# A change to a kernel

A Trainium2 kernel in raw Bass. Each change is traced through the code before it is run; then its result is given, and at the end why.

## The inputs

From the reference program:

~~~python
kernel_name = 'mk_seq_postln_d1_jaxref_r4_65d54b'
~~~

The reference program's inputs, by name, type and shape:

~~~text
L0_attn_x: float32 [8, 512, 256]
L0_attn_w_qkv: float32 [768, 256]
L0_attn_w_ky: float32 [256, 256]
L0_attn_w_proj: float32 [256, 256]
L0_ffn_w1_w: float32 [1024, 256]
L0_ffn_w1_s: float32 [1024]
L0_ffn_w2_w: float32 [1024, 256]
L0_ffn_w2_s: float32 [1024]
L0_ffn_h1_w: float32 [1024, 1024]
L0_ffn_h1_s: float32 [1024]
L0_ffn_h2_w: float32 [1024, 1024]
L0_ffn_h2_s: float32 [1024]
L0_ffn_w3_w: float32 [256, 1024]
L0_ffn_w3_s: float32 [256]
~~~

## The kernel

This version passes the check below. Parts that the changes do not touch are left out, as marked.

~~~python
import math
from contextlib import ExitStack
import numpy as np
import concourse.bass as bass
from concourse import mybir
F32 = mybir.dt.float32
F32R = mybir.dt.float32r
I32 = mybir.dt.int32
ALU = mybir.AluOpType
ACT = mybir.ActivationFunctionType
AX = mybir.AxisListType
P = 128
BATCH, T, D = 8, 512, 256
H, HD = 16, 16
F = 1024
TI = T // P
DT = D // P
FT = F // P
HU = H // 2
PAIRS = HU // 2
UNITS = 2 * BATCH
SW = 32
QUAD = P // SW
ONE, EXP = HD, HD + 1
EPS = 1e-6
LN_EPS = 1e-5
CLIP = 15.0
FF_COLS = {}
# ... lines 29 to 32 left out
FF_TOTAL = _at
PIECE = 512
PIECES = FF_TOTAL // PIECE
STEPS = 4
LN_STEPS = 3 * TI + 1
ATT_STEPS = 4
CHUNKS = 3
BEATS = 2 * CHUNKS
LAG = BEATS + CHUNKS
CHUNK_TILES = (((0, 0),), ((0, 3), (P, 1)), ((0, 2),))
CHUNK_COLS = (512, 512, 256)
DIAGONALS = (1, 2, 1)
KEEP_FROM = (P, 0, P)
RING = 3
BANK_PAIRS = 3
FIRST_CHECK = 3
class Unit:
    def __init__(self, batch, half):
        self.batch, self.half = batch, half
        self.index = 2 * batch + half
    def shift(self, n):
        half = self.half + n
        return Unit(self.batch + half // 2, half % 2)
def reach(engine, sem, value):
    if isinstance(value, int) and value <= 0:
        return
    engine.wait_ge(sem, value)
def reach_alone(engine, sem, value, passed):
    reach(engine, sem, value)
    engine.sem_inc(passed, 1)
def attention_phase(nc, a, x1, wf, differ_sum):
    with ExitStack() as ctx:
        def sb(name, shape, dt=F32):
            return ctx.enter_context(nc.sbuf_tensor(name, shape, dt))
        def sem(name):
            return ctx.enter_context(nc.semaphore(name))
        score = ctx.enter_context(nc.psum_tensor("score_banks", [P, 2 * BANK_PAIRS, T], F32))
        acc = ctx.enter_context(nc.psum_tensor("acc_bank", [P, T], F32))
        misc = ctx.enter_context(nc.psum_tensor("misc_bank", [P, T], F32))
# ... lines 72 to 79 left out
        xq, xv = sb("xq", [P, DT, T]), sb("xv", [P, DT, T])
# ... lines 81 to 112 left out
        xq_in, xv_in, xn_in = sem("xq_in"), sem("xv_in"), sem("xn_in")
        q_ready, ky_ready, k_ready, v_ready = sem("q_ready"), sem("ky_ready"), sem("k_ready"), sem("v_ready")
        q0_made, q1_made, ky_made, k_made, v_made = sem("q0_made"), sem("q1_made"), sem("ky_made"), sem("k_made"), sem("v_made")
        y_scores, w_scores = sem("y_scores"), sem("w_scores")
        exp_done, e_clipped, e_masked, e_summed = sem("exp_done"), sem("e_clipped"), sem("e_masked"), sem("e_summed")
# ... lines 118 to 125 left out
        turned, turned_kept = sem("turned"), sem("turned_kept")
        proj_ready, res_made = sem("proj_ready"), sem("res_made")
        ln_step, root_made = sem("ln_step"), sem("root_made")
        x1_stored = sem("x1_stored")
        piece_in = [sem(f"piece_in{t}") for t in range(2)]
        piece_split, piece_compared = sem("piece_split"), sem("piece_compared")
        differ_added, wf_copied = sem("differ_added"), sem("wf_copied")
        pool_passed, sp_passed, dve_passed = sem("pool_passed"), sem("sp_passed"), sem("dve_passed")
        norm_tiles = dict(passed=dve_passed, ln_step=ln_step, root_made=root_made, res=res, stats=stats, mv=mv, var_eps=var_eps,
                          minus_half=minus_half, rstd=rstd)
        block = ctx.enter_context(nc.Block())
        def lanes(r):
            return slice(SW * r, SW * r + SW)
        def y_beat(k, t):
            return BEATS * k.index + t
        def w_beat(k, t):
            return BEATS * k.index + t - LAG
        def weights_of(k, t):
            return (k.shift(-1), t - CHUNKS) if t >= CHUNKS else (k.shift(-2), t + CHUNKS)
        def y_pair(t, i):
            return (4 * t + i) % BANK_PAIRS
        def w_pair(t, i):
            return (4 * t + 2 + i) % BANK_PAIRS
        def pair_banks(p, cols):
            return score[:, 2 * p:2 * p + 2, 0:cols]
        def landed(k, s):
            f, of = (k.index - FIRST_CHECK, s - 1) if s else (k.index - FIRST_CHECK - 1, STEPS - 1)
            return piece_in[of % 2], 32 * f + 16 * (of // 2) + 16
        def of_quad(cols, g):
            return cols.rearrange("p i (r g) -> p i r g", g=2)[:, :, :, g]
        ALL, NONE = (0, 1, 2, 3, 4, 5), ()
        def run(slot, fori):
            slot(Unit(0, 0), w=NONE, before=(False, False))
            slot(Unit(0, 1), w=(3, 4, 5), before=(True, False), x=1)
            slot(Unit(1, 0))
            slot(Unit(1, 1), x=2, divide=0, check="first")
            with fori(2, BATCH - 1) as j:
                slot(Unit(j, 0), out=j - 2, first_in_loop=True, check="mid")
                slot(Unit(j, 1), x=j + 1, divide=j - 1, norm=j - 2, check="mid")
            slot(Unit(BATCH - 1, 0), out=BATCH - 3, first_in_loop=True, check="last")
            slot(Unit(BATCH - 1, 1), project=False, divide=BATCH - 2, norm=BATCH - 3)
            slot(Unit(BATCH, 0), y=False, project=False, out=BATCH - 2)
            slot(Unit(BATCH, 1), y=False, project=False, w=(0, 1, 2), before=(False, True), divide=BATCH - 1, norm=BATCH - 2)
            slot(Unit(BATCH + 1, 0), y=False, project=False, w=NONE, before=(False, False), out=BATCH - 1)
            slot(Unit(BATCH + 1, 1), y=False, project=False, w=NONE, before=(False, False), norm=BATCH - 1)
        def sums_of(t, y, w, before):
            return before if t == 0 else (y, t - 1 in w)
        def beat_before(k, t):
            return (k, t - 1) if t else (k.shift(-1), BEATS - 1)
        @block.sync
        def _(sp):
            sp.dma_start(xq[:], a["xt"][0]).then_inc(xq_in, 16)
            for n in range(3):
                sp.dma_start(w_raw[:, :, n, :], a["w4"][:, :, n, :]).then_inc(kind_in[n], 16)
            sp.dma_start(ident[:], a["ident"]).then_inc(consts_in, 16)
            sp.dma_start(w_in[:, :, 3, :], a["w4"][:, :, 3, :]).then_inc(kind_in[3], 16)
            sp.dma_start(wp[:], a["wp"]).then_inc(consts_in, 16)
            sp.dma_start(tri[:], a["tri"]).then_inc(consts_in, 16)
            sp.dma_start(count[:], a["count"]).then_inc(consts_in, 16)
            def load_piece(k, s, check):
                n = STEPS * (k.index - FIRST_CHECK) + s
                if check != "last":
                    reach_alone(sp, piece_compared, n - 1, sp_passed)
                    reach_alone(sp, wf_copied, 16 * (n - 1), sp_passed)
                    sp.dma_start(piece[s % 2][:], a["wf"][n]).then_inc(piece_in[s % 2], 16)
                if check != "first" or s > 0:
                    reach_alone(sp, *landed(k, s), sp_passed)
                    sp.dma_start(wf[n - 1], piece[(s - 1) % 2][:]).then_inc(wf_copied, 16)
            def slot(k, y=True, x=None, out=None, norm=None, check=None, **_):
                if y and k.half == 0:
                    reach_alone(sp, k_ready, k.index, sp_passed)
                    sp.dma_start(xv[:], a["xt"][k.batch]).then_inc(xv_in, 16)
                if x is not None:
                    reach_alone(sp, q_ready, 2 * x, sp_passed)
                    sp.dma_start(xq[:], a["xt"][x]).then_inc(xq_in, 16)
                if check:
                    load_piece(k, 0, check)
                if out is not None:
                    reach_alone(sp, x1_stored, 16 * out, sp_passed)
                    sp.dma_start(res[:], a["xn"][out]).then_inc(xn_in, 16)
                if check and check != "last":
                    load_piece(k, 1, check)
                if norm is not None:
                    reach_alone(sp, ln_step, LN_STEPS * (norm + 1), sp_passed)
                    sp.dma_start(x1[norm], res[:]).then_inc(x1_stored, 16)
                if check and check != "last":
                    load_piece(k, 2, check)
                    load_piece(k, 3, check)
            run(slot, sp.Fori)
            sp.wait_ge(x1_stored, 16 * BATCH)
            sp.wait_ge(wf_copied, 16 * PIECES)
        @block.gpsimd
        def _(pool):
            for t in range(2):
                nc.gpsimd.memset(v_aug[t][:, :, :, HD:SW], 0.0)
            nc.gpsimd.memset(minus_half[:], -0.5)
            nc.gpsimd.memset(sum_exp[:], 0.0).then_inc(made_once, 1)
            pool.wait_ge(made_once, 1)
            for t in range(2):
                nc.gpsimd.memset(v_aug[t][:, :, :, ONE:ONE + 1], 1.0)
            nc.gpsimd.memset(sum_exp[:, EXP:EXP + 1], 1.0).then_inc(made_once, 1)
            def mask_e(k, t):
                reach_alone(pool, e_clipped, y_beat(k, t) + 1, pool_passed)
                n = DIAGONALS[t % CHUNKS]
                tiles = e_ring[:, t % RING, :, 0:P * n].rearrange("p h (b c) -> p h b c", b=n)
                nc.gpsimd.affine_select(out=tiles, in_=tiles, compare_op=ALU.is_ge, fill=0.0, base=0,
                                        pattern=[[0, QUAD], [0, n], [1, P]], channel_multiplier=-1).then_inc(e_masked, 1)
            def base_times(b):
                reach(pool, v_sum_copied, 2 * (b + 1))
                reach(pool, base_made, 2 * (b + 1))
                reach(pool, turned, 2 * b)
                nc.gpsimd.tensor_tensor(base_v[:].rearrange("p i h d -> p (i h) d"), v_sum[:].rearrange("p i h d -> p (i h) d"),
                                        base[:].rearrange("p i h -> p (i h)").unsqueeze(2).to_broadcast([P, TI * H, HD]),
                                        ALU.mult).then_inc(base_step, 1)
                nc.gpsimd.tensor_tensor(base_sum[:], base[:], count[:].unsqueeze(2).to_broadcast([P, TI, H]),
                                        ALU.mult).then_inc(base_step, 1)
            def slot(k, y=True, divide=None, norm=None, **_):
                for t in range(BEATS):
                    if t == 0 and divide is not None:
                        base_times(divide)
                    if y:
                        mask_e(k, t)
                    if t == 0 and norm is not None:
                        norm_root(nc, pool, norm, norm_tiles)
            run(slot, pool.Fori)
        @block.scalar
        def _(act):
            nc.scalar.preload_act_table_set("natural_log_exp_and_others")
            def natural_order(n):
                act.wait_ge(kind_in[n], 16)
                for kt in range(DT):
                    for half in range(2):
                        m = slice(P * half, P * half + P)
                        nc.scalar.copy(w_in[:, kt, n, m].rearrange("p (q r d) -> p q r d", q=PAIRS, r=2),
                                       w_raw[:, kt, n, m].rearrange("p (r d q) -> p q r d", r=2, d=HD)).then_inc(kind_made, 1)
            def q_keep(u):
                reach(act, q_ready, u.index + 1)
                reach(act, y_scores, BEATS * (u.index - 1))
                reach(act, qc_made, 2 * (u.index - 1))
                nc.scalar.mul(q[0][u.half][:], misc[:], in_quad[:, 0:1]).then_inc(q0_made, 1)
            def ky_keep(u):
                reach(act, ky_ready, u.index + 1)
                reach(act, y_scores, BEATS * (u.index - 1))
                nc.scalar.copy(ky[u.half][:], misc[:]).then_inc(ky_made, 1)
            def k_keep(u):
                reach(act, k_ready, u.index + 1)
                reach(act, w_scores, BEATS * (u.index - 1))
                nc.scalar.copy(key[u.half][:], misc[:]).then_inc(k_made, 1)
            def v_keep(u):
                reach(act, v_ready, u.index + 1)
                reach(act, w_summed, BEATS * (u.index - 1))
                reach(act, v_sum_ready, u.index - 1)
                nc.scalar.copy(v_aug[u.half][:, :, :, 0:HD],
                               misc[:].rearrange("p (i h d) -> p i h d", i=TI, h=HU)).then_inc(v_made, 1)
            def exps(k, t):
                cols = CHUNK_COLS[t % CHUNKS]
                reach(act, e_summed, y_beat(k, t) - RING + 1)
                reach(act, y_scores, y_beat(k, t) + 1)
                for i in range(2):
                    nc.scalar.activation(e_ring[:, t % RING, 2 * i:2 * i + 2, 0:cols], pair_banks(y_pair(t, i), cols),
                                         ACT.Exp).then_inc(exp_done, 1)
            def logs(k, t):
                cols = CHUNK_COLS[t % CHUNKS]
                reach(act, abs_done, 2 * w_beat(k, t) + 2)
                tiles = w_ring[:, t % RING, :, 0:cols]
                nc.scalar.activation(tiles, tiles, ACT.Ln, bias=1.0).then_inc(ln_done, 1)
            def base_make(v):
                reach(act, cols_step, 4 * v.index + 4)
                if v.half == 0:
                    reach(act, base_step, 2 * v.batch)
                nc.scalar.activation(base[:, :, HU * v.half:HU * v.half + HU], c_cols[:, :, HU:2 * HU], ACT.Ln,
                                     bias=1.0, scale=EPS).then_inc(base_made, 1)
            def v_sum_keep(v):
                reach(act, v_sum_ready, v.index + 1)
                if v.half == 0:
                    reach(act, base_step, 2 * v.batch)
                nc.scalar.copy(v_sum[:, :, HU * v.half:HU * v.half + HU, :],
                               misc[:].rearrange("p (i h d) -> p i h d", i=TI, h=HU)).then_inc(v_sum_copied, 1)
            def turn_keep(b, ct):
                reach(act, turned, 2 * b + ct + 1)
                reach(act, proj_ready, 2 * b)
                nc.scalar.copy(att_t[:, ct, :], misc[:]).then_inc(turned_kept, 1)
            def copy_sums(k, g, sums):
                if sums[0]:
                    reach(act, e_summed, y_beat(k, CHUNKS * g + CHUNKS))
                if sums[1]:
                    reach(act, w_summed, w_beat(k, CHUNKS * g + CHUNKS))
                reach(act, acc_flipped, 2 * k.index + g)
                nc.scalar.copy(acc_copy[:], acc[:]).then_inc(acc_copied, 1)
            def keep_att(k, g, aggs):
                u, m = weights_of(k, CHUNKS * g)
                if aggs:
                    reach(act, agg_kept, 2 * k.index + g + 1)
                else:
                    reach(act, acc_flipped, 2 * k.index + g + 1)
                if m == 0 and u.half == 0:
                    reach(act, att_step, ATT_STEPS * (u.batch - 1) + 2)
                sums = misc[:].rearrange("p (i r c) -> p i r c", i=TI, c=SW)
                heads = att_raw[:, :, HU * u.half:HU * u.half + HU, :].rearrange("p i (r g) c -> p i r g c", g=2)
                nc.scalar.copy(heads[:, :, :, m // CHUNKS, :], sums[:, :, :, 0:HD + 1]).then_inc(att_kept, 1)
            def piece_halve(k, s):
                n = STEPS * (k.index - FIRST_CHECK) + s - 1
                reach(act, *landed(k, s))
                reach(act, piece_compared, n)
                nc.scalar.copy(piece_hi[:], piece[(s - 1) % 2][:]).then_inc(piece_split, 1)
            def slot(k, y=True, project=True, w=ALL, before=(True, True), out=None, check=None, **_):
                for t in range(BEATS):
                    sums = sums_of(t, y, w, before)
                    if y:
                        exps(k, t)
                    if t == 0 and 3 in w:
                        v_sum_keep(k.shift(-1))
                    if t == 1 and before[1]:
                        keep_att(k.shift(-1), 1, before[0])
                    if t == 2 and 3 in w:
                        base_make(k.shift(-1))
                    if t == 4 and 0 in w:
                        keep_att(k, 0, y)
                    if t == 5 and y:
                        v_keep(k)
                    if sums[1]:
                        logs(*beat_before(k, t))
                    if t in (0, 1) and out is not None:
                        turn_keep(out, t)
                    if t == 3 and project:
                        ky_keep(k.shift(1))
                    if t == 4 and project:
                        q_keep(k.shift(1))
                    if t == 5 and y:
                        k_keep(k)
                    if t < STEPS and check and (check != "first" or t > 0) and (check != "last" or t == 0):
                        piece_halve(k, t)
                    if t == 0 and any(before):
                        copy_sums(k.shift(-1), 1, before)
                    if t == CHUNKS and (y or 0 in w):
                        copy_sums(k, 0, (y, 0 in w))
            natural_order(0)
            natural_order(2)
            act.wait_ge(quads_made, 3)
            q_keep(Unit(0, 0))
            ky_keep(Unit(0, 0))
            run(slot, act.Fori)
        @block.vector
        def _(dve):
            nc.vector.memset(differ_sum[:], 0.0).then_inc(differ_added, 1)
            def natural_order(n):
                dve.wait_ge(kind_in[n], 16)
                for kt in range(DT):
                    for half in range(2):
                        m = slice(P * half, P * half + P)
                        nc.vector.tensor_copy(w_in[:, kt, n, m].rearrange("p (q r d) -> p q r d", q=PAIRS, r=2),
                                              w_raw[:, kt, n, m].rearrange("p (r d q) -> p q r d", r=2, d=HD)).then_inc(kind_made, 1)
            def make_quads():
                dve.wait_ge(consts_in, 64)
                for g in range(2):
                    mine = ident[:].rearrange("p (r g d) -> p r g d", r=QUAD, g=2)[:, :, g, :]
                    nc.vector.tensor_reduce(in_quad[:, g:g + 1], mine, AX.XY, ALU.add).then_inc(quads_made, 1)
                dve.wait_ge(quads_made, 2)
                nc.vector.tensor_scalar(in_quad[:], in_quad[:], HD ** -0.5, None, ALU.mult).then_inc(quads_made, 1)
                dve.wait_ge(quads_made, 3)
            def make_keep():
                for at in range(0, T + P, P):
                    nc.vector.tensor_copy(keep[:, at:at + P], tri[:, min(at // (2 * P), 1), :]).then_inc(keep_made, 1)
                dve.wait_ge(keep_made, 5)
                nc.vector.tensor_scalar(keep[:], keep[:], 31, 31, ALU.logical_shift_left, ALU.arith_shift_right).then_inc(keep_made, 1)
                dve.wait_ge(keep_made, 6)
                nc.vector.tensor_scalar(keep[:], keep[:], 0x7FFFFFFF, None, ALU.bitwise_and).then_inc(keep_made, 1)
                dve.wait_ge(keep_made, 7)
            def q_keep(u):
                reach(dve, q0_made, u.index + 1)
                reach(dve, y_scores, BEATS * (u.index - 1))
                reach(dve, qc_made, 2 * (u.index - 1))
                nc.vector.tensor_scalar(q[1][u.half][:], misc[:], in_quad[:, 1:2], None, ALU.mult).then_inc(q1_made, 1)
            def clip(k, t):
                cols = CHUNK_COLS[t % CHUNKS]
                reach(dve, exp_done, 2 * y_beat(k, t) + 2)
                tiles = e_ring[:, t % RING, :, 0:cols]
                nc.vector.tensor_scalar(tiles, tiles, math.exp(CLIP), math.exp(-CLIP), ALU.min, ALU.max).then_inc(e_clipped, 1)
            def absolute(k, t):
                cols = CHUNK_COLS[t % CHUNKS]
                at = KEEP_FROM[t % CHUNKS]
                reach(dve, w_summed, w_beat(k, t) - RING + 1)
                reach(dve, w_scores, w_beat(k, t) + 1)
                for i in range(2):
                    nc.vector.tensor_tensor(w_ring[:, t % RING, 2 * i:2 * i + 2, 0:cols].bitcast(I32),
                                            pair_banks(w_pair(t, i), cols).bitcast(I32),
                                            keep[:, at:at + cols].unsqueeze(1).to_broadcast([P, 2, cols]),
                                            ALU.bitwise_and).then_inc(abs_done, 1)
            def keep_agg(k, g):
                reach(dve, acc_flipped, 2 * k.index + g + 1)
                reach(dve, base_made, k.index)
                sums = misc[:].rearrange("p (i r c) -> p i r c", i=TI, c=SW)
                nc.vector.tensor_scalar(of_quad(agg_eps[:, :, HU:2 * HU], g), sums[:, :, :, EXP], EPS, EPS,
                                        ALU.add, ALU.add).then_inc(agg_kept, 1)
            def factors(v):
                start = 4 * v.index
                reach(dve, agg_kept, 2 * (v.index + 1))
                reach(dve, spread_ready, v.index)
                nc.vector.tensor_scalar(agg_eps[:, :, 0:HU], agg_eps[:, :, HU:2 * HU], EPS, None, ALU.add).then_inc(cols_step, 1)
                reach(dve, cols_step, start + 1)
                nc.vector.reciprocal(c_cols[:], agg_eps[:]).then_inc(cols_step, 1)
                reach(dve, cols_step, start + 2)
                nc.vector.tensor_copy(c_spread[:], c_cols[:, :, 0:HU].unsqueeze(3).to_broadcast([P, TI, HU, HD])).then_inc(cols_step, 2)
            def qc_make(v):
                reach(dve, spread_ready, v.index + 1)
                reach(dve, q0_made, v.index + 1)
                reach(dve, q1_made, v.index + 1)
                reach(dve, w_scores, BEATS * (v.index - 1))
                for g in range(2):
                    nc.vector.tensor_tensor(qc[g][v.half][:], misc[:], q[g][v.half][:], ALU.mult).then_inc(qc_made, 1)
            def normalise(b):
                start = ATT_STEPS * b
                reach(dve, att_kept, 4 * (b + 1))
                reach(dve, base_step, 2 * (b + 1))
                reach(dve, turned, 2 * b)
                raw = att_raw[:].rearrange("p i h c -> p (i h) c")
                sums = base_v[:].rearrange("p i h d -> p (i h) d")
                nc.vector.scalar_tensor_tensor(out=att_den[:], in0=raw[:, :, ONE], scalar=EPS,
                                               in1=base_sum[:].rearrange("p i h -> p (i h)"),
                                               op0=ALU.add, op1=ALU.add).then_inc(att_step, 1)
                nc.vector.tensor_tensor(sums, sums, raw[:, :, 0:HD], ALU.add).then_inc(att_step, 1)
                reach(dve, att_step, start + 2)
                nc.vector.reciprocal(att_inv[:], att_den[:]).then_inc(att_step, 1)
                reach(dve, att_step, start + 3)
                nc.vector.tensor_tensor(sums, sums,
                                        att_inv[:].unsqueeze(2).to_broadcast([P, TI * H, HD]), ALU.mult).then_inc(att_step, 1)
            def residual(b, half):
                reach(dve, xn_in, 16 * (b + 1))
                reach(dve, proj_ready, 2 * b + half + 1)
                two = slice(2 * half, 2 * half + 2)
                nc.vector.tensor_tensor(res[:, two, :], misc[:].rearrange("p (i d) -> p i d", i=2), res[:, two, :],
                                        ALU.add).then_inc(res_made, 1)
            def compare_piece(k, s):
                f, of = (k.index - FIRST_CHECK, s - 1) if s else (k.index - FIRST_CHECK - 1, STEPS - 1)
                reach(dve, piece_split, STEPS * f + of + 1)
                reach(dve, differ_added, f + 1)
                nc.vector.scalar_tensor_tensor(out=piece_hi[:], in0=piece[of % 2][:], scalar=1.0, in1=piece_hi[:].bitcast(F32),
                                               op0=ALU.mult, op1=ALU.not_equal,
                                               accum_out=differ[:, of:of + 1]).then_inc(piece_compared, 1)
                if of == STEPS - 1:
                    reach(dve, piece_compared, STEPS * (f + 1))
                    nc.vector.tensor_tensor(differ_sum[:], differ_sum[:], differ[:], ALU.add).then_inc(differ_added, 1)
            def slot(k, y=True, project=True, w=ALL, before=(True, True), divide=None, out=None, norm=None, check=None, **_):
                for t in range(BEATS):
                    if t == 1 and before[0]:
                        keep_agg(k.shift(-1), 1)
                        factors(k.shift(-1))
                    if t == 2 and 3 in w:
                        qc_make(k.shift(-1))
                    if t == 3 and out is not None:
                        residual(out, 1)
                    if t == 4 and y:
                        keep_agg(k, 0)
                    if t == 1 and norm is not None:
                        norm_apply(nc, dve, norm, norm_tiles)
                    if y:
                        clip(k, t)
                    if t in w:
                        absolute(k, t)
                    if t == 2 and out is not None:
                        residual(out, 0)
                    if t == 4 and project:
                        q_keep(k.shift(1))
                    if t == 4 and out is not None:
                        reach(dve, res_made, 2 * out + 2)
                        norm_statistics(nc, dve, out, norm_tiles)
                    if t == 5 and divide is not None:
                        normalise(divide)
                    if t < STEPS and check and (check != "first" or t > 0) and (check != "last" or t == 0):
                        compare_piece(k, t)
            natural_order(1)
            make_quads()
            q_keep(Unit(0, 0))
            make_keep()
            run(slot, dve.Fori)
        @block.tensor
        def _(pe):
            misc_readers = []
            def take_misc(*readers):
                for s, count in misc_readers:
                    reach(pe, s, count)
                misc_readers[:] = readers
            def project_t(u, kind, x, done):
                m = slice(P * u.half, P * u.half + P)
                for kt in range(DT):
                    mm = nc.tensor.matmul(misc[:], w_in[:, kt, kind, m], x[:, kt, :], start=kt == 0, stop=kt == DT - 1)
                mm.then_inc(done, 1)
            def q_proj(u):
                take_misc((q0_made, u.index + 1), (q1_made, u.index + 1))
                reach(pe, xq_in, 16 * (u.batch + 1))
                project_t(u, 0, xq, q_ready)
            def ky_proj(u):
                take_misc((ky_made, u.index + 1))
                reach(pe, xq_in, 16 * (u.batch + 1))
                project_t(u, 1, xq, ky_ready)
            def k_proj(u):
                take_misc((k_made, u.index + 1))
                reach(pe, xv_in, 16 * (u.batch + 1))
                project_t(u, 2, xv, k_ready)
            def v_proj(u):
                take_misc((v_made, u.index + 1))
                reach(pe, xv_in, 16 * (u.batch + 1))
                m = slice(P * u.half, P * u.half + P)
                for i in range(TI):
                    tok = slice(P * i, P * i + P)
                    for kt in range(DT):
                        mm = nc.tensor.matmul(misc[:, tok], xv[:, kt, tok], w_in[:, kt, 3, m], start=kt == 0, stop=kt == DT - 1)
                mm.then_inc(v_ready, 1)
            def scores(t, pair, left, right):
                for at, j in CHUNK_TILES[t % CHUNKS]:
                    for r in range(QUAD):
                        mm = nc.tensor.matmul(score[:, 2 * pair(t, r // 2) + r % 2, at:at + T - P * j],
                                              left[lanes(r), P * j:P * j + P], right[lanes(r), P * j:T], start=True, stop=True)
                return mm
            def scores_y(k, t):
                n, m = y_beat(k, t), w_beat(k, t)
                reach(pe, q0_made, k.index + 1)
                reach(pe, q1_made, k.index + 1)
                reach(pe, ky_made, k.index + 1)
                reach(pe, exp_done, 2 * n)
                reach(pe, abs_done, 2 * m - 1)
                scores(t, y_pair, ky[k.half], q[t // CHUNKS][k.half]).then_inc(y_scores, 1)
            def scores_w(k, t, y):
                n, m = y_beat(k, t), w_beat(k, t)
                u, at = weights_of(k, t)
                reach(pe, k_made, u.index + 1)
                reach(pe, qc_made, 2 * u.index + 2)
                reach(pe, abs_done, 2 * m)
                reach(pe, exp_done, 2 * n + 1 if y else BEATS * UNITS * 2)
                scores(t, w_pair, key[u.half], qc[at // CHUNKS][u.half]).then_inc(w_scores, 1)
            def sum_keys(t, ring, stationary, first, last):
                for at, j in CHUNK_TILES[t % CHUNKS]:
                    for r in range(QUAD):
                        mm = nc.tensor.matmul(acc[lanes(r), P * j:T], stationary(j, r), ring[:, t % RING, r, at:at + T - P * j],
                                              start=first and t % CHUNKS == 0, stop=last and t % CHUNKS == CHUNKS - 1)
                return mm
            def sum_exps(k, t, alone):
                reach(pe, e_masked, y_beat(k, t) + 1)
                if t % CHUNKS == 0:
                    reach(pe, acc_copied, 2 * k.index + t // CHUNKS)
                sum_keys(t, e_ring, lambda j, r: sum_exp[:], True, alone).then_inc(e_summed, 1)
            def sum_weights(k, t, alone):
                u, m = weights_of(k, t)
                reach(pe, ln_done, w_beat(k, t) + 1)
                reach(pe, v_made, u.index + 1)
                if alone and t % CHUNKS == 0:
                    reach(pe, acc_copied, 2 * k.index + t // CHUNKS)
                sum_keys(t, w_ring, lambda j, r: v_aug[u.half][:, j, 2 * r + m // CHUNKS, :], alone, True).then_inc(w_summed, 1)
            def flip_sums(k, g, sums):
                n = 2 * k.index + g
                readers = []
                if sums[0]:
                    readers.append((agg_kept, n + 1))
                if sums[1]:
                    readers.append((att_kept, n - 2))
                take_misc(*readers)
                reach(pe, acc_copied, n + 1)
                for i in range(TI):
                    mm = nc.tensor.transpose(misc[:, P * i:P * i + P], acc_copy[:, P * i:P * i + P], ident[:])
                mm.then_inc(acc_flipped, 1)
            def spread_c(v):
                take_misc((qc_made, 2 * v.index + 2))
                reach(pe, cols_step, 4 * (v.index + 1))
                for i in range(TI):
                    mm = nc.tensor.transpose(misc[:, P * i:P * i + P],
                                             c_spread[:, i, :, :].rearrange("p h d -> p (h d)"), ident[:])
                mm.then_inc(spread_ready, 1)
            def sum_values(v):
                take_misc((v_sum_copied, v.index + 1))
                reach(pe, v_made, v.index + 1)
                values = v_aug[v.half][:, :, :, 0:HD]
                mm = nc.tensor.matmul(misc[:], tri[:, 0, :], values.rearrange("p i h d -> p (i h) d"), start=True, stop=False)
                for i in range(1, TI):
                    for j in range(i):
                        mm = nc.tensor.matmul(misc[:, P * i:P * i + P], tri[:, 1, :], v_aug[v.half][:, j, :, 0:HD],
                                              start=False, stop=(i == TI - 1 and j == i - 1))
                mm.then_inc(v_sum_ready, 1)
            def turn(b, ct):
                take_misc((turned_kept, 2 * b + ct + 1))
                reach(pe, att_step, ATT_STEPS * (b + 1))
                for i in range(TI):
                    mm = nc.tensor.transpose(misc[:, P * i:P * i + P], att[:, i, P * ct:P * ct + P], ident[:])
                mm.then_inc(turned, 1)
            def project_out(b, half):
                take_misc((res_made, 2 * b + half + 1))
                reach(pe, turned_kept, 2 * (b + 1))
                for i2 in range(2):
                    i = 2 * half + i2
                    tok = slice(P * i, P * i + P)
                    for ct in range(DT):
                        mm = nc.tensor.matmul(misc[:, D * i2:D * i2 + D], att_t[:, ct, tok], wp[:, ct, :],
                                              start=ct == 0, stop=ct == DT - 1)
                mm.then_inc(proj_ready, 1)
            def slot(k, y=True, project=True, w=ALL, before=(True, True), out=None, first_in_loop=False, **_):
                if first_in_loop:
                    misc_readers[:] = [(k_made, k.index)]
                for t in range(BEATS):
                    sums = sums_of(t, y, w, before)
                    last = beat_before(k, t)
                    if y:
                        scores_y(k, t)
                    if t == 0 and 3 in w:
                        sum_values(k.shift(-1))
                    if t == 1 and any(before):
                        flip_sums(k.shift(-1), 1, before)
                    if t == 2 and 3 in w:
                        spread_c(k.shift(-1))
                    if t == 3 and out is not None:
                        project_out(out, 1)
                    if t == 4 and (y or 0 in w):
                        flip_sums(k, 0, (y, 0 in w))
                    if t == 5 and y:
                        v_proj(k)
                    if sums[0]:
                        sum_exps(*last, not sums[1])
                    if t in w:
                        scores_w(k, t, y)
                    if t in (0, 1) and out is not None:
                        turn(out, t)
                    if t == 2 and out is not None:
                        project_out(out, 0)
                    if t == 3 and project:
                        ky_proj(k.shift(1))
                    if t == 4 and project:
                        q_proj(k.shift(1))
                    if t == 5 and y:
                        k_proj(k)
                    if sums[1]:
                        sum_weights(*last, not sums[0])
            pe.wait_ge(kind_made, 3 * 2 * DT)
            q_proj(Unit(0, 0))
            ky_proj(Unit(0, 0))
            pe.wait_ge(kind_in[3], 16)
            pe.wait_ge(consts_in, 64)
            pe.wait_ge(made_once, 2)
            run(slot, pe.Fori)
def norm_statistics(nc, dve, b, s):
    base = LN_STEPS * b
    for i in range(TI):
        nc.vector.bn_stats(s["stats"][:, i, :], s["res"][:, i, :]).then_inc(s["ln_step"], 1)
    reach_alone(dve, s["ln_step"], base + TI, s["passed"])
    for i in range(TI):
        nc.vector.bn_aggr(s["mv"][:, i, :], s["stats"][:, i, :]).then_inc(s["ln_step"], 1)
    reach(dve, s["ln_step"], base + 2 * TI)
    nc.vector.tensor_scalar(s["var_eps"][:], s["mv"][:, :, 1], LN_EPS, None, ALU.add).then_inc(s["ln_step"], 1)
def norm_root(nc, pool, b, s):
    reach(pool, s["ln_step"], LN_STEPS * b + 2 * TI + 1)
    nc.gpsimd.tensor_tensor(s["rstd"][:], s["var_eps"][:], s["minus_half"][:], ALU.pow).then_inc(s["root_made"], 1)
def norm_apply(nc, dve, b, s):
    reach(dve, s["root_made"], b + 1)
    for i in range(TI):
        nc.vector.tensor_scalar(s["res"][:, i, :], s["res"][:, i, :], s["mv"][:, i, 0:1], s["rstd"][:, i:i + 1],
                                ALU.subtract, ALU.mult).then_inc(s["ln_step"], 1)
def feed_forward_phase(nc, a, x1, wf, differ_sum, out):
    with ExitStack() as ctx:
        def sb(name, shape, dt=F32):
            return ctx.enter_context(nc.sbuf_tensor("f_" + name, shape, dt))
        def sem(name):
            return ctx.enter_context(nc.semaphore("f_" + name))
        def bank(name):
            return ctx.enter_context(nc.psum_tensor("f_" + name, [P, 512], F32))
        RING = 4
# ... lines 688 to 713 left out
        LAYER_TILES = 4 * FT
# ... lines 715 to 718 left out
        y_ready, y_scaled = sem("y_ready"), sem("y_scaled")
        res_made = sem("res_made")
        ln_step, root_made, minus_half_made = sem("ln_step"), sem("root_made"), sem("minus_half_made")
        stored = sem("stored")
        sp_passed, dve_passed = sem("sp_passed"), sem("dve_passed")
        norm = dict(passed=dve_passed, ln_step=ln_step, root_made=root_made, res=res, stats=stats, mv=mv, var_eps=var_eps,
                          minus_half=minus_half, rstd=rstd)
        block = ctx.enter_context(nc.Block())
        @block.sync
        def _(sp):
            sp.dma_start(x_turn[:], x1[0]).then_inc(turn_in, 16)
            sp.dma_start(ident[:], a["ident"]).then_inc(ident_in, 16)
            for n, (at, kt, cols) in FF_COLS.items():
                there = w_all[:, at:at + kt * cols].rearrange("p (n c) -> p n c", c=PIECE)
                sp.dma_start(there.bitcast(F32), wf[at // PIECE:(at + kt * cols) // PIECE].rearrange("n p c -> p n c")
                             ).then_inc(w_in[n], 16)
                if n == "w1":
                    sp.dma_start(scales[:], a["scales"]).then_inc(consts_in, 16)
                if n == "w2":
                    for i in range(2):
                        sp.dma_start(s3[:, i, :], a["s3"].partition_broadcast(P)).then_inc(consts_in, 16)
            def load(c):
                reach_alone(sp, turned, 2 * c + 2, sp_passed)
                sp.dma_start(x_turn[:], x1[(c + 1) % BATCH]).then_inc(turn_in, 16)
                reach_alone(sp, res_made, 2 * c, sp_passed)
                sp.dma_start(x_res[:], x1[c]).then_inc(res_in, 16)
            def store(c):
                reach_alone(sp, ln_step, LN_STEPS * c + LN_STEPS, sp_passed)
                sp.dma_start(out[c].rearrange("(i p) d -> p i d", p=P), res[:]).then_inc(stored, 16)
            load(0)
            with sp.Fori(1, BATCH) as c:
                load(c)
                store(c - 1)
            store(BATCH - 1)
            sp.wait_ge(stored, 16 * BATCH)
        @block.gpsimd
        def _(pool):
            nc.gpsimd.memset(minus_half[:], -0.5).then_inc(minus_half_made, 1)
            pool.wait_ge(minus_half_made, 1)
            with pool.Fori(0, BATCH) as c:
                norm_root(nc, pool, c, norm)
        @block.scalar
        def _(act):
            def turn_hi(c, ct):
                act.wait_ge(turned, 2 * c + ct + 1)
                nc.scalar.copy(xt_hi[:, ct, :], turn_bank[ct][:]).then_inc(turned_hi, 1)
            def gated(c, m):
                act.wait_ge(f_ready, LAYER_TILES * c + 2 * m + 1)
                if m >= 2:
                    act.wait_ge(gate_done, FT * c + m - 1)
                nc.scalar.activation(silu[m % 2][:], f_bank[2 * m % RING][:], ACT.Silu,
                                     scale=scales[:, 0, m:m + 1]).then_inc(silu_done, 1)
            def gate_hi(c, m):
                act.wait_ge(gate_done, FT * c + m + 1)
                nc.scalar.copy(ha_hi[:, m, :], h_full[m % 2][:]).then_inc(h_hi_made, 1)
            def gelu(c, layer, m):
                n = FT * layer + m
                act.wait_ge(f_ready, LAYER_TILES * c + FT + n + 1)
                act.wait_ge(h_split, 3 * FT * c + n - 1)
                nc.scalar.activation(h_full[m % 2][:], f_bank[m % RING][:], ACT.Gelu,
                                     scale=scales[:, 1 + layer, m:m + 1]).then_inc(gelu_done, 1)
            for ct in range(DT):
                turn_hi(0, ct)
            act.wait_ge(consts_in, 48)
            with act.Fori(0, BATCH) as c:
                for m in range(FT):
                    gated(c, m)
                    if m > 0:
                        gate_hi(c, m - 1)
                gate_hi(c, FT - 1)
                for layer in (1, 2):
                    for m in range(FT):
                        gelu(c, layer, m)
                        if layer == 2 and m in (3, 4):
                            turn_hi(c + 1, m - 3)
        @block.vector
        def _(dve):
# ... lines 796 to 800 left out
            def turn_lo(c, ct):
                dve.wait_ge(turned_hi, 2 * c + ct + 1)
                nc.vector.tensor_tensor(xt_lo[:, ct, :], turn_bank[ct][:], xt_hi[:, ct, :].bitcast(F32),
                                        ALU.subtract).then_inc(turned_lo, 1)
            def lo(c, n, hi_buf, lo_buf):
                m = n % FT
                dve.wait_ge(h_hi_made, 3 * FT * c + n + 1)
                nc.vector.tensor_tensor(lo_buf[:, m, :], h_full[m % 2][:], hi_buf[:, m, :].bitcast(F32),
                                        ALU.subtract).then_inc(h_split, 1)
            def gate(c, m):
                dve.wait_ge(f_ready, LAYER_TILES * c + 2 * m + 2)
                dve.wait_ge(silu_done, FT * c + m + 1)
                if m >= 2:
                    dve.wait_ge(h_split, 3 * FT * c + m - 1)
                nc.vector.scalar_tensor_tensor(out=h_full[m % 2][:], in0=f_bank[(2 * m + 1) % RING][:],
                                               scalar=scales[:, 1, m:m + 1], in1=silu[m % 2][:],
                                               op0=ALU.mult, op1=ALU.mult).then_inc(gate_done, 1)
            def output(c, part):
# ... lines 819 to 825 left out
                if part == 3:
                    dve.wait_ge(res_in, 16 * c + 16)
                    for half in range(2):
                        two = slice(2 * half, 2 * half + 2)
                        dve.wait_ge(y_scaled, 2 * c + half + 1)
                        nc.vector.tensor_tensor(res[:, two, :], res[:, two, :], x_res[:, two, :], ALU.add).then_inc(res_made, 1)
                if part == 4:
                    dve.wait_ge(res_made, 2 * c + 2)
                    norm_statistics(nc, dve, c, norm)
                if part == 6:
                    norm_apply(nc, dve, c, norm)
            def chunk(c, before=None):
                for m in range(FT):
                    gate(c, m)
                    if m > 0:
                        lo(c, m - 1, ha_hi, ha_lo)
                    if before is not None:
                        output(before, m)
                lo(c, FT - 1, ha_hi, ha_lo)
                for layer in (1, 2):
# ... lines 846 to 861 left out
        def _(pe):
            pe.wait_ge(ones_made, 1)
            nc.tensor.matmul(out_bank[0][0:1, 0:STEPS], ones[:, 1:2], differ_sum[:], start=True,
                             stop=True).then_inc(differ_summed, 1)
            pe.wait_ge(ident_in, 16)
            def turn(c):
                pe.wait_ge(turn_in, 16 * c + 16)
                for ct in range(DT):
                    for i in range(TI):
                        mm = nc.tensor.transpose(turn_bank[ct][:, P * i:P * i + P], x_turn[:, i, P * ct:P * ct + P], ident[:])
                    mm.then_inc(turned, 1)
            def layers(dt):
                def both(out, weight, hi, lo, first, last, weight_left=True):
                    for n, half in enumerate((hi, lo)):
                        left, right = (weight, half) if weight_left else (half, weight)
                        mm = nc.tensor.matmul(out, left.bitcast(dt), right.bitcast(dt),
                                              start=first and n == 0, stop=last and n == 1)
                    return mm
                with pe.Fori(0, BATCH) as c:
# ... lines 881 to 892 left out
                    for layer, (name, hi, lo) in enumerate((("h1", ha_hi, ha_lo), ("h2", hb_hi, hb_lo))):
                        pe.wait_ge(w_in[name], 16)
                        for m in range(FT):
# ... lines 896 to 906 left out
                            if layer == 1 and m == 3:
                                pe.wait_ge(turned_lo, 2 * c + 2)
                                turn(c + 1)
                    pe.wait_ge(w_in["w3"], 16)
                    for i in range(TI):
                        tok = slice(P * i, P * i + P)
                        for kt in range(FT):
                            if i == 0:
                                pe.wait_ge(h_split, 3 * FT * c + 2 * FT + kt + 1)
                            mm = both(out_bank[i // 2][:, D * (i % 2):D * (i % 2) + D], w["w3"][:, kt, :],
                                      ha_hi[:, kt, tok], ha_lo[:, kt, tok], kt == 0, kt == FT - 1, weight_left=False)
                        if i % 2:
                            mm.then_inc(y_ready, 1)
            turn(0)
            pe.wait_ge(inexact_made, 1)
            bits = pe.value_load(inexact[0:1, 0:1], min_val=0)
# ... lines 923 to 926 left out
def build(nc, a, out):
    x1 = nc.dram_tensor("x1", [BATCH, P, TI, D], F32, kind="Internal").ap()
    wf = nc.dram_tensor("wf_copy", [PIECES, P, PIECE], F32, kind="Internal").ap()
    with nc.sbuf_tensor("differ_sum", [P, STEPS], F32) as differ_sum:
        attention_phase(nc, a, x1, wf, differ_sum)
        feed_forward_phase(nc, a, x1, wf, differ_sum, out)
def kernel(L0_attn_x, L0_attn_w_qkv, L0_attn_w_ky, L0_attn_w_proj, L0_ffn_w1_w, L0_ffn_w1_s, L0_ffn_w2_w,
# ... lines 934 to 936 left out
    def tiles(w):
        return w.T.reshape(-1, P, w.shape[0]).transpose(1, 0, 2)
# ... lines 939 to 958 left out
    arrays = {f"in_{n}": np.ascontiguousarray(v) for n, v in arrays.items()}
    nc = bacc.Bacc("TRN2", target_bir_lowering=False, num_devices=1)
    a = {n[3:]: nc.dram_tensor(n, v.shape, mybir.dt.from_np(v.dtype), kind="ExternalInput").ap() for n, v in arrays.items()}
    out = nc.dram_tensor("out", (BATCH, T, D), F32, kind="ExternalOutput").ap()
# ... lines 963 to 965 left out
~~~

## The check

Each version is built for the chip and then run in the instruction-level simulator with its race detector on. The run must end, and the outputs must be finite and agree with the reference within bounds. A version can fail by a data race, a semaphore race, a deadlock, NaN or inf, wrong values, a read of memory that it has not written, or a refusal by the build. The simulator fills memory that was never written with NaN and refuses most reads of bytes that still belong to an earlier tile.

## Change 1, to the kernel above

~~~diff
--- before.py
+++ after.py
@@ -193,7 +193,7 @@
                     sp.dma_start(wf[n - 1], piece[(s - 1) % 2][:]).then_inc(wf_copied, 16)
             def slot(k, y=True, x=None, out=None, norm=None, check=None, **_):
                 if y and k.half == 0:
-                    reach_alone(sp, k_ready, k.index, sp_passed)
+                    reach_alone(sp, v_ready, k.index, sp_passed)
                     sp.dma_start(xv[:], a["xt"][k.batch]).then_inc(xv_in, 16)
                 if x is not None:
                     reach_alone(sp, q_ready, 2 * x, sp_passed)
@@ -205,12 +205,12 @@
                     sp.dma_start(res[:], a["xn"][out]).then_inc(xn_in, 16)
                 if check and check != "last":
                     load_piece(k, 1, check)
+                if check and check != "last":
+                    load_piece(k, 2, check)
+                    load_piece(k, 3, check)
                 if norm is not None:
                     reach_alone(sp, ln_step, LN_STEPS * (norm + 1), sp_passed)
                     sp.dma_start(x1[norm], res[:]).then_inc(x1_stored, 16)
-                if check and check != "last":
-                    load_piece(k, 2, check)
-                    load_piece(k, 3, check)
             run(slot, sp.Fori)
             sp.wait_ge(x1_stored, 16 * BATCH)
             sp.wait_ge(wf_copied, 16 * PIECES)
@@ -243,10 +243,10 @@
                 for t in range(BEATS):
                     if t == 0 and divide is not None:
                         base_times(divide)
+                    if t == 4 and norm is not None:
+                        norm_root(nc, pool, norm, norm_tiles)
                     if y:
                         mask_e(k, t)
-                    if t == 0 and norm is not None:
-                        norm_root(nc, pool, norm, norm_tiles)
             run(slot, pool.Fori)
         @block.scalar
         def _(act):
@@ -339,20 +339,22 @@
                         keep_att(k.shift(-1), 1, before[0])
                     if t == 2 and 3 in w:
                         base_make(k.shift(-1))
+                    if t == 3 and y:
+                        k_keep(k)
                     if t == 4 and 0 in w:
                         keep_att(k, 0, y)
                     if t == 5 and y:
                         v_keep(k)
                     if sums[1]:
                         logs(*beat_before(k, t))
-                    if t in (0, 1) and out is not None:
-                        turn_keep(out, t)
-                    if t == 3 and project:
+                    if t == 0 and out is not None:
+                        turn_keep(out, 0)
+                    if t == 1 and project:
                         ky_keep(k.shift(1))
+                    if t == 2 and out is not None:
+                        turn_keep(out, 1)
                     if t == 4 and project:
                         q_keep(k.shift(1))
-                    if t == 5 and y:
-                        k_keep(k)
                     if t < STEPS and check and (check != "first" or t > 0) and (check != "last" or t == 0):
                         piece_halve(k, t)
                     if t == 0 and any(before):
@@ -472,23 +474,23 @@
                         factors(k.shift(-1))
                     if t == 2 and 3 in w:
                         qc_make(k.shift(-1))
-                    if t == 3 and out is not None:
-                        residual(out, 1)
                     if t == 4 and y:
                         keep_agg(k, 0)
-                    if t == 1 and norm is not None:
-                        norm_apply(nc, dve, norm, norm_tiles)
                     if y:
                         clip(k, t)
                     if t in w:
                         absolute(k, t)
-                    if t == 2 and out is not None:
-                        residual(out, 0)
+                    if t == 2 and norm is not None:
+                        residual(norm, 1)
+                    if t == 3 and norm is not None:
+                        reach(dve, res_made, 2 * norm + 2)
+                        norm_statistics(nc, dve, norm, norm_tiles)
                     if t == 4 and project:
                         q_keep(k.shift(1))
-                    if t == 4 and out is not None:
-                        reach(dve, res_made, 2 * out + 2)
-                        norm_statistics(nc, dve, out, norm_tiles)
+                    if t == 4 and norm is not None:
+                        norm_apply(nc, dve, norm, norm_tiles)
+                    if t == 5 and out is not None:
+                        residual(out, 0)
                     if t == 5 and divide is not None:
                         normalise(divide)
                     if t < STEPS and check and (check != "first" or t > 0) and (check != "last" or t == 0):
@@ -616,9 +618,9 @@
                         mm = nc.tensor.matmul(misc[:, D * i2:D * i2 + D], att_t[:, ct, tok], wp[:, ct, :],
                                               start=ct == 0, stop=ct == DT - 1)
                 mm.then_inc(proj_ready, 1)
-            def slot(k, y=True, project=True, w=ALL, before=(True, True), out=None, first_in_loop=False, **_):
+            def slot(k, y=True, project=True, w=ALL, before=(True, True), out=None, norm=None, first_in_loop=False, **_):
                 if first_in_loop:
-                    misc_readers[:] = [(k_made, k.index)]
+                    misc_readers[:] = [(v_made, k.index)]
                 for t in range(BEATS):
                     sums = sums_of(t, y, w, before)
                     last = beat_before(k, t)
@@ -630,8 +632,8 @@
                         flip_sums(k.shift(-1), 1, before)
                     if t == 2 and 3 in w:
                         spread_c(k.shift(-1))
-                    if t == 3 and out is not None:
-                        project_out(out, 1)
+                    if t == 3 and y:
+                        k_proj(k)
                     if t == 4 and (y or 0 in w):
                         flip_sums(k, 0, (y, 0 in w))
                     if t == 5 and y:
@@ -640,16 +642,18 @@
                         sum_exps(*last, not sums[1])
                     if t in w:
                         scores_w(k, t, y)
-                    if t in (0, 1) and out is not None:
-                        turn(out, t)
+                    if t == 0 and out is not None:
+                        turn(out, 0)
+                    if t == 1 and project:
+                        ky_proj(k.shift(1))
                     if t == 2 and out is not None:
-                        project_out(out, 0)
-                    if t == 3 and project:
-                        ky_proj(k.shift(1))
+                        turn(out, 1)
+                    if t == 2 and norm is not None:
+                        project_out(norm, 1)
                     if t == 4 and project:
                         q_proj(k.shift(1))
-                    if t == 5 and y:
-                        k_proj(k)
+                    if t == 5 and out is not None:
+                        project_out(out, 0)
                     if sums[1]:
                         sum_weights(*last, not sums[0])
             pe.wait_ge(kind_made, 3 * 2 * DT)
~~~

### Trace

1. The hunks in order.
 - SP: the reload of `xv` waits on `v_ready` instead of `k_ready`. Pieces 2 and 3 move ahead of the `x1[norm]` store.
 - Pool: `norm_root` moves from after `mask_e` at t=0 to before `mask_e` at t=4.
 - ACT: `k_keep` moves from t=5 to t=3, before `logs`. `ky_keep` moves from t=3 to t=1. `turn_keep(out,1)` moves from t=1 to t=2.
 - DVE: `residual(·,1)`, statistics and `norm_apply` move to the `norm` slot at t=2, 3, 4. `residual(out,0)` moves to t=5.
 - PE: `misc_readers` seed is `v_made`. `k_proj` goes to t=3, `ky_proj` to t=1, `turn(out,1)` to t=2, `project_out(norm,1)` to t=2, `project_out(out,0)` to t=5.

2. Order of `misc` (one bank) on PE in a loop slot k with half 0 (out set): t0 `sum_values(k-1)`, `turn(out,0)`; t1 `flip_sums(k-1,1)`, `ky_proj(k+1)`; t2 `spread_c`, `turn(out,1)`; t3 `k_proj(k)`; t4 `flip_sums(k,0)`, `q_proj(k+1)`; t5 `v_proj(k)`, `project_out(out,0)`. Half 1: the same without turns and without `project_out(out,0)`, with `project_out(norm,1)` at t2 after `spread_c`. Each calls `take_misc`, which waits for the previous user's readers.

3. The seed: `misc_readers[:] = [(v_made, k.index)]`. At loop entry k=(2,0), index 4, the previous slot is (1,1), index 3, with no `out`, so its last user is `v_proj(3)`, reader (v_made,4). On the back edge the previous slot is (j-1,1), half 1, `out` None, last `v_proj`. The last user is v again, count k.index. The seed for (7,0) matches too.

4. Is `xv` safe? Its readers are `k_proj` at t=3 and `v_proj` at t=5, so v is last. SP waits `v_ready >= k.index`, meaning `v_proj(k-1)` completed; PE completes in order, so `k_proj(k-1)` is done as well. The load for batch b feeds `k_proj(2b)` at t=3 through `xv_in` 16(b+1).

5. Is `key` safe? `k_keep(u)` overwrites `key[u.half]`, last read by `scores_w` of unit u-2. It waits `w_scores >= BEATS*(u.index-1)`. `w_beat = 6*index+t-9`; unit u-2's weights end at slot u, t=2: w_beat = 6u-7, so a count of 6u-6 is needed, which is 6(u-1), exactly that wait. PE issues `k_proj(u)` at t=3 after `scores_w(u,3)`, which uses unit u-1. That `scores_w` needs `k_made >= u`, which is slot u-1's keep. At t=3, `weights_of` gives (k-1,0). No cycle through `key`.

6. Is `ky`/`xq` safe? `ky_keep(k+1)` at t1 waits `y_scores >= 6*k.index`, meaning all y beats of slot k-1; `ky[(k+1).half]` was last read by slot k-1. It holds. `ky_proj(k+1)` needs `xq` of the batch of k+1: for k=(j,1), x=j+1 is loaded at SP in that slot, waiting `q_ready >= 2x`, i.e. `q_proj(2x-1)` complete, at PE slot (j,0) t4. For half 0, ky reads the same batch's `xq`, already loaded. The last `xq` reader of batch j is `q_proj` of unit 2j+1, in slot (j,0) at t4, after `ky_proj` of it at t1. Closed.

7. SP order in slot (j,1): x load, piece 0, piece 1, 2, 3, then the `x1` store. In slot (j,0): xv load, piece 0, `x1_stored >= 16*out`, `xn` load, pieces. Piece s waits on `piece_compared` n-1, which DVE issues by t=s. Does the xv load, now waiting on `v_ready` k.index (slot k-1 t5), block anything? SP at (j,0) starts after the store of (j-1,1), whose wait is `ln_step 11... ` in fact LN_STEPS = 13 per norm, completed by DVE t4 of that slot. PE's `k_proj(k)` needs `xv` at t=3. Nothing upstream waits on a later one.

8. `res` chain: the `xn` load at (j,0) for out=j-2 waits on `x1_stored` 16*(j-2), the store of norm j-3 issued in slot (j-1,1). DVE `residual(out,0)` at t5 of (j,0) waits `xn_in` 16(out+1) and `proj_ready` 2out+1. Then in (j,1), `residual(norm,1)` waits `proj_ready` 2norm+2. `project_out(norm,1)` waits on `res_made` 2norm+1 through the reader list of `project_out(norm,0)`, whose successor is `sum_values` at t0 of (j,1). DVE's `residual(out,0)` is before that slot. Fine.

9. DVE at t=3 of half 1: waits `res_made` 2norm+2, then statistics; `var_eps` count is 13n+9. Pool `norm_root` at t=4, before `mask_e(k,4)`, waits `ln_step` 13n+9. DVE `norm_apply` at t=4 comes after `clip(k,4)`, `absolute(k,4)` and `q_keep`. Does `clip(4)` depend on the Pool? `clip(4)` needs exps(4), which need `e_summed >= y_beat-2`, i.e. beat t=1 summed, masked already by Pool before `norm_root`. `absolute(4)` needs `w_scores` at t=4; PE's `scores_w(4)` follows `sum_exps` of t=3, needing `mask_e(k,3)`, before `norm_root`. Pool's `norm_root` needs only DVE t=3. No cycle. In the last slots y is False and `norm_root` still runs.

10. `turn` and `att`: `turn(out,0)` at t0 and `turn(out,1)` at t2; `att_step` 4(out+1) comes from `normalise(divide)`, out=j-2 while (j-1,1) divides j-2. `base_times(j-1)` at Pool (j,1) waits `turned >= 2(j-1)`, reached at (j,0) t2. `att_t` is written by `turn_keep(b)` after `proj_ready >= 2b`, so `project_out(b-1,1)` at slot (·,1) t2 is done earlier. `project_out(out,0)` at t5 needs `turned_kept` 2(out+1). `turn_keep(out,1)` on ACT at t2 sits after `exps` and `logs`; PE's `turn(out,1)` is t2 after `scores_w(2)`.

11. ACT in-order check at t=3: order `exps(3)`, `k_keep(k)`, `logs(t2)`. `k_keep` waits `k_ready`, by PE `k_proj` at t3, issued before `sum_exps(t2)` and `scores_w(3)`. Before it PE issues `scores_y(3)`, which needs `exp_done` 2n, `abs_done` 2m-1 with m the beat at t3, i.e. absolutes of t=2 (first half), from DVE at t2, and `q0_made`. `take_misc` for `k_proj` waits `turned_kept` 2out+2 (half 0), ACT t2, or `res_made` 2norm+2 (half 1), DVE t2 after `absolute(2)`. All precede. Its second wait: `w_scores >= 6(u-1)` is `scores_w(k,2)`, PE t2. `absolute(2)` waits `w_summed >= w_beat-2`, fed by earlier `logs`. No cycle.

12. ACT t=4 `keep_att(k,0)` waits `agg_kept` of `flip_sums(k,0)`, whose `take_misc` now waits `k_made`, ACT t3: done. `flip_sums` needs `acc_copied` from ACT t3 end, after `piece_halve(k,3)`, which needs piece 2 and `piece_compared` from DVE t2. Half-1 DVE t3 puts statistics before `compare_piece(3)`, no PE dependence there beyond `res_made`. At t1, `flip_sums(k-1,1)` must wait for `turned_kept` 2out+1, ACT t0, before `copy_sums`. `ky_keep` at ACT t1 follows `keep_att(k-1,1)` and `logs`; PE `spread_c` at t2 waits `ky_made`. DVE `qc_make` t2 is before `clip(2)`; fine.

13. `v_keep(k)` at t5 waits `v_sum_ready >= u-1` and `w_summed >= 6(u-1)`. PE `v_proj` follows `scores_y(5)`; its `take_misc` waits `q0/q1_made`, t4. `w_summed` 6u-6 needs beat 6u-7, slot u t2, summed at t3. Next `project_out(out,0)` at t5 waits `v_made`, then `scores_w(5)` precedes it. DVE `residual(out,0)` follows `absolute(5)`. `normalise` (half 1) is alone.

14. First and last slots: (0,0) has w=NONE, `k_proj(0)` at t3 reads `xv`, with SP having loaded it (`reach` skips 0). `ky_proj(1)` at t1, `take_misc` after `flip_sums` absent: readers are ky_made 1. PE prologue fits. Slot (8,1): norm=6, `project_out(6,1)` t2; `out` slots (8,0)→6, (9,0)→7; (9,1) norm=7 with `project_out(7,1)` after (9,0)'s `project_out(7,0)`. The (7,1) `norm=5` matches (7,0) out=5. Statistics overwrite `mv` only after the prior `norm_apply` on DVE.
 `sem` waits on `ln_step` with count 13n+4: DVE's own previous `norm_apply` increments on the same queue, ordered; SP's store wait is satisfied after them, and `reach_alone` marks `dve_passed`.

15. Race on statistics across batches: `rstd` is rewritten by Pool at norm+1, after `ln_step` 13(n+1)+9, which follows the earlier `norm_apply`. `stats` of n+1 follow the store via `xn_in`. `xn` load overwrites `res` only after `x1_stored`. The riskiest new accesses are `key` in `k_keep`, closed by `reach(act, w_scores, BEATS * (u.index - 1))`, and `xv`, closed by `v_ready`. No fault was found; the remaining risk is a semaphore-race report on a wait whose ordering was incidental. The forecast is a pass.

Verdict before the run: it passes the check (chance of passing: 80 in 100).

### Result

The version passed the check. It also gave the right result on a Trainium2 chip.

## Why change 1 passed

A near version failed with a data race:

~~~text
RaceCondition: Single-core race (core 0)
READ(xv) without proper synchronization with prior op WRITE(xv) that updates xv_in to 32, but this READ only waited on xv_in >= 16. The prior op is SDMA packets on HWDGE queue of SP (qSPDynamicHW) engines 0,1,2,3,4,5,6,7,8,9,10,11,12,13,14,15 (#11 on engine 0).
Prior Instruction I-68 :  SP DMACopy out=[dt.float32@xv_set:[[1024, 128], [1, 1024]]] in=[dt.float32@in_xt_set+131072:[[1024, 128], [1, 1024]]] queue=qSPDynamicHW mode=Copy oob_is_err=True cce_op=AluOpType.bypass single_packet=False ant_dge_precooked=True  update:S[xv_in]+=16
[cut]
~~~

From that version to this one:

~~~diff
--- before.py
+++ after.py
@@ -194,5 +194,5 @@
             def slot(k, y=True, x=None, out=None, norm=None, check=None, **_):
                 if y and k.half == 0:
-                    reach_alone(sp, k_ready, k.index, sp_passed)
+                    reach_alone(sp, v_ready, k.index, sp_passed)
                     sp.dma_start(xv[:], a["xt"][k.batch]).then_inc(xv_in, 16)
                 if x is not None:
~~~

The change swaps the order of the two readers of `xv`. In the passing kernel `v_proj(k)` and then `k_proj(k)` ran at t=5, so `k_ready` marked the last read. Now `k_proj(k)` runs at t=3 and `v_proj(k)` at t=5, so `v_ready` marks it, and the reload before batch k.batch must wait `reach_alone(sp, v_ready, k.index, sp_passed)`. A count of k.index means `v_proj` of the unit before has finished; the Trainium skill's TensorE page states that matmuls complete in program order, so the earlier `k_proj` has finished too.

The near version differs only in waiting on `k_ready`. At unit index 2 that is met once `k_proj` of index 1 is done at t=3, while `v_proj` of index 1 still has to read batch 0 at t=5. The message shows this: the source offset 131072 is 512 × 256, one batch, so I-68 loads batch 1 and takes `xv_in` to 32, while the READ waited only for 16, which is `16 * (u.batch + 1)` for batch 0. The reader is not named; it is likely that `v_proj`. The same misordering recurs at later batches by the code (not run).

The rule, from the code: where the readers are all matmuls on PE, a reload waits on the last reader in issue order.

The trace in hindsight. The forecast was right. Step 4 decided it: `v_proj` at t=5 is the last reader of `xv`, and `v_ready` at k.index covers it; the near version's message supports this.

Step 5 is false where it says "PE issues `k_proj(u)` at t=3 after `scores_w(u,3)`". In the new code `k_proj(k)` stands before `sum_exps` and `scores_w` of t=3, as step 11 says. The `key` conclusion stands, because `k_keep` waits `w_scores` 6(u-1), whose last beat 6u-7 is slot u, t=2, already issued.

Step 7's stray "11" is replaced there by 13, the right value of `LN_STEPS`.

The result settles the doubt about an incidental semaphore order left in step 15.

To carry over. When a change reorders two matmuls that read a reloaded buffer, check that the reload waits on the semaphore of whichever is now issued last, at the count for the last unit using the old data; matmuls complete in program order, so this covers the earlier one too.
